# Scoring once per superblock with a deeper ring of hidden slots, and the attention spread split into two 64-column matmuls per pair

A Trainium2 kernel in raw Bass, reviewed for correctness before it was run.

## The reference

~~~python
import numpy as np
import jax
import jax.numpy as jnp
def _softmax(x, axis=-1):
    return jax.nn.softmax(x, axis=axis)
def _gelu(x):
    return jax.nn.gelu(x, approximate=True)
def _silu(x):
    return jax.nn.silu(x)
def _sigmoid(x):
    return jax.nn.sigmoid(x)
def _layernorm(x, axis=-1, eps=1e-05):
    m = jnp.mean(x, axis=axis, keepdims=True)
    v = jnp.var(x, axis=axis, keepdims=True)
    return (x - m) / jnp.sqrt(v + eps)
def _scatter_add(tgt, idx, src, axis=0):
    return tgt.at[idx].add(src)
def _segment_sum(src, seg, n):
    return jax.ops.segment_sum(src, seg, n)
kernel_name = 'mk_rec_standalone_d1_rec_r8_1fd4c3'
def setup_inputs(seed: int=0):
    np.random.seed(seed)
    _w = jnp.asarray
    def _rec_inputs():
        import jax
        import jax.numpy as jnp
        _rk = jax.random.key(seed)
        r_candidate_features = -0.000928989 + 1.00043 * jax.random.normal(jax.random.fold_in(_rk, 1), (512, 128), jnp.float32)
        r_history_features = -7.74141e-05 + 0.99993 * jax.random.normal(jax.random.fold_in(_rk, 2), (512, 200, 128), jnp.float32)
        r_history_length = jax.random.randint(jax.random.fold_in(_rk, 3), (512,), 1, 201, jnp.int32)
        return (r_candidate_features, r_history_features, r_history_length)
    r_candidate_features, r_history_features, r_history_length = _rec_inputs()
    def _L0_rec_setup():
        import jax, jax.numpy as jnp
        import numpy as np
        B, S, F, E, A = (1024, 200, 128, 64, 64)
        H1, H2, H3 = (128, 64, 32)
        EPS = 1e-05
        def _bn(x, g, be, m, v):
            return (x - m) * jax.lax.rsqrt(v + EPS) * g + be
        key = jax.random.key(seed)
        ks = jax.random.split(key, 24)
        w = lambda k, shape: jax.random.normal(k, shape, dtype=jnp.float32) * 0.05
        inp = {'candidate_features': jax.random.normal(ks[0], (B, F), dtype=jnp.float32), 'history_features': jax.random.normal(ks[1], (B, S, F), dtype=jnp.float32), 'history_length': jax.random.randint(ks[2], (B,), 1, S + 1, dtype=jnp.int32), 'Wi': w(ks[3], (F, E)), 'bi': jnp.zeros((E,), jnp.float32), 'Wq': w(ks[4], (E, A)), 'Wk': w(ks[5], (E, A)), 'Wv': w(ks[6], (A,)), 'W1': w(ks[7], (3 * E, H1)), 'b1': jnp.zeros((H1,), jnp.float32), 'g1': jnp.ones((H1,), jnp.float32), 'be1': jnp.zeros((H1,), jnp.float32), 'm1': w(ks[8], (H1,)), 'v1': jax.random.uniform(ks[9], (H1,), jnp.float32, 0.5, 1.5), 'W2': w(ks[10], (H1, H2)), 'b2': jnp.zeros((H2,), jnp.float32), 'g2': jnp.ones((H2,), jnp.float32), 'be2': jnp.zeros((H2,), jnp.float32), 'm2': w(ks[11], (H2,)), 'v2': jax.random.uniform(ks[12], (H2,), jnp.float32, 0.5, 1.5), 'W3': w(ks[13], (H2, H3)), 'b3': jnp.zeros((H3,), jnp.float32), 'g3': jnp.ones((H3,), jnp.float32), 'be3': jnp.zeros((H3,), jnp.float32), 'm3': w(ks[14], (H3,)), 'v3': jax.random.uniform(ks[15], (H3,), jnp.float32, 0.5, 1.5), 'Wo': w(ks[16], (H3, 1)), 'bo': jnp.zeros((1,), jnp.float32)}
        return inp
    _L0_rec_all = _L0_rec_setup()
    _L0_rec_in = {k: v for k, v in _L0_rec_all.items() if k in ('Wi', 'bi', 'Wq', 'Wk', 'Wv', 'W1', 'b1', 'g1', 'be1', 'm1', 'v1', 'W2', 'b2', 'g2', 'be2', 'm2', 'v2', 'W3', 'b3', 'g3', 'be3', 'm3', 'v3', 'Wo', 'bo')}
    del _L0_rec_all
    return {'r_candidate_features': r_candidate_features, 'r_history_features': r_history_features, 'r_history_length': r_history_length, 'L0_rec_Wi': _L0_rec_in['Wi'], 'L0_rec_bi': _L0_rec_in['bi'], 'L0_rec_Wq': _L0_rec_in['Wq'], 'L0_rec_Wk': _L0_rec_in['Wk'], 'L0_rec_Wv': _L0_rec_in['Wv'], 'L0_rec_W1': _L0_rec_in['W1'], 'L0_rec_b1': _L0_rec_in['b1'], 'L0_rec_g1': _L0_rec_in['g1'], 'L0_rec_be1': _L0_rec_in['be1'], 'L0_rec_m1': _L0_rec_in['m1'], 'L0_rec_v1': _L0_rec_in['v1'], 'L0_rec_W2': _L0_rec_in['W2'], 'L0_rec_b2': _L0_rec_in['b2'], 'L0_rec_g2': _L0_rec_in['g2'], 'L0_rec_be2': _L0_rec_in['be2'], 'L0_rec_m2': _L0_rec_in['m2'], 'L0_rec_v2': _L0_rec_in['v2'], 'L0_rec_W3': _L0_rec_in['W3'], 'L0_rec_b3': _L0_rec_in['b3'], 'L0_rec_g3': _L0_rec_in['g3'], 'L0_rec_be3': _L0_rec_in['be3'], 'L0_rec_m3': _L0_rec_in['m3'], 'L0_rec_v3': _L0_rec_in['v3'], 'L0_rec_Wo': _L0_rec_in['Wo'], 'L0_rec_bo': _L0_rec_in['bo']}
def reference(r_candidate_features, r_history_features, r_history_length, L0_rec_Wi, L0_rec_bi, L0_rec_Wq, L0_rec_Wk, L0_rec_Wv, L0_rec_W1, L0_rec_b1, L0_rec_g1, L0_rec_be1, L0_rec_m1, L0_rec_v1, L0_rec_W2, L0_rec_b2, L0_rec_g2, L0_rec_be2, L0_rec_m2, L0_rec_v2, L0_rec_W3, L0_rec_b3, L0_rec_g3, L0_rec_be3, L0_rec_m3, L0_rec_v3, L0_rec_Wo, L0_rec_bo):
    import jax
    import jax.numpy as jnp
    def _L0_rec_ref(candidate_features, history_features, history_length, Wi, bi, Wq, Wk, Wv, W1, b1, g1, be1, m1, v1, W2, b2, g2, be2, m2, v2, W3, b3, g3, be3, m3, v3, Wo, bo):
        import jax, jax.numpy as jnp
        import numpy as np
        B, S, F, E, A = (1024, 200, 128, 64, 64)
        H1, H2, H3 = (128, 64, 32)
        EPS = 1e-05
        def _bn(x, g, be, m, v):
            return (x - m) * jax.lax.rsqrt(v + EPS) * g + be
        cand = candidate_features @ Wi + bi
        hist = history_features @ Wi + bi
        qh = cand @ Wq
        kh = hist @ Wk
        hidden = jax.nn.relu(qh[:, None, :] + kh)
        scores = hidden @ Wv
        seq = jnp.arange(hist.shape[1])
        mask = seq[None, :] < history_length[:, None]
        scores = jnp.where(mask, scores, -1000000000.0)
        attn = jax.nn.softmax(scores, axis=1)
        interest = jnp.einsum('bs,bse->be', attn, hist)
        lens = history_length[:, None].astype(hist.dtype)
        avg = jnp.sum(hist * mask[:, :, None], axis=1) / lens
        x = jnp.concatenate([interest, cand, avg], axis=1)
        x = jax.nn.relu(_bn(x @ W1 + b1, g1, be1, m1, v1))
        x = jax.nn.relu(_bn(x @ W2 + b2, g2, be2, m2, v2))
        x = jax.nn.relu(_bn(x @ W3 + b3, g3, be3, m3, v3))
        logits = x @ Wo + bo
        return jax.nn.sigmoid(logits)[:, 0]
    y = _L0_rec_ref(r_candidate_features, r_history_features, r_history_length, L0_rec_Wi, L0_rec_bi, L0_rec_Wq, L0_rec_Wk, L0_rec_Wv, L0_rec_W1, L0_rec_b1, L0_rec_g1, L0_rec_be1, L0_rec_m1, L0_rec_v1, L0_rec_W2, L0_rec_b2, L0_rec_g2, L0_rec_be2, L0_rec_m2, L0_rec_v2, L0_rec_W3, L0_rec_b3, L0_rec_g3, L0_rec_be3, L0_rec_m3, L0_rec_v3, L0_rec_Wo, L0_rec_bo)
    return y
_drawn_inputs = setup_inputs
def setup_inputs(seed=0):
    import zlib
    import numpy as np
    out = dict(_drawn_inputs(seed))
    spreads = {'L0_rec_bi': (0.0, 0.8),
     'L0_rec_b1': (0.0, 2.0),
     'L0_rec_g1': (1.0, 0.6),
     'L0_rec_be1': (0.0, 0.8),
     'L0_rec_b2': (0.0, 2.0),
     'L0_rec_g2': (1.0, 0.6),
     'L0_rec_be2': (0.0, 2.0),
     'L0_rec_b3': (0.0, 2.0),
     'L0_rec_g3': (1.0, 0.6),
     'L0_rec_be3': (0.0, 2.0)}
    factors = {'r_candidate_features': 8.0,
     'r_history_features': 8.0,
     'L0_rec_Wi': 8.0,
     'L0_rec_Wq': 8.0,
     'L0_rec_Wk': 8.0,
     'L0_rec_Wv': 8.0,
     'L0_rec_W1': 8.0,
     'L0_rec_m1': 37.767,
     'L0_rec_v1': 8.0,
     'L0_rec_W2': 8.0,
     'L0_rec_m2': 64.0,
     'L0_rec_v2': 8.0,
     'L0_rec_W3': 8.0,
     'L0_rec_m3': 64.0,
     'L0_rec_v3': 8.0,
     'L0_rec_Wo': 3.724}
    for name, (base, spread) in spreads.items():
        noise = np.random.default_rng([zlib.crc32(name.encode()), seed]).standard_normal(out[name].shape)
        drawn = base * np.exp(spread * noise) if base else spread * noise
        out[name] = jnp.asarray(drawn.astype(out[name].dtype))
    for name, factor in factors.items():
        out[name] = (out[name] * factor).astype(out[name].dtype)
    return out
~~~

## The kernel before

This version passed the check below.

~~~python
from contextlib import ExitStack
import concourse.bass as bass
from concourse import mybir
F32 = mybir.dt.float32
BF16 = mybir.dt.bfloat16
I32 = mybir.dt.int32
ALU = mybir.AluOpType
ACT = mybir.ActivationFunctionType
AX_X = mybir.AxisListType.X
USERS, SEQ, FEAT, EMB = 512, 200, 128, 64
HID1, HID2, HID3 = 128, 64, 32
BN_EPS = 1e-05
MASKED = -1000000000.0
HALF = USERS // 2
QUADS = HALF // 2
QCOLS = 2 * SEQ
BATCHES = HALF // 4
SB_PAIRS = 8
SB_QUADS = SB_PAIRS // 2
SB_BATCHES = SB_PAIRS // 4
SUPERBLOCKS = HALF // SB_PAIRS
BODY_QUADS = 16
BODY_PAIRS = 2 * BODY_QUADS
BODY_BATCHES = BODY_QUADS // 2
BODY_SBS = BODY_QUADS // SB_QUADS
BODIES = QUADS // BODY_QUADS
MLP_PARTS = (slice(0, HALF - BODY_PAIRS), slice(HALF - BODY_PAIRS, HALF))
LOAD_SLOTS = 4
HID_SLOTS = 4
DELAY = 9
COPIES = 3
USER_ROWS = 2 * SB_BATCHES
PARAM_COLS = {}
_at = 0
for _name, _width in (("wi", EMB), ("wiT", FEAT), ("wk", EMB), ("wq", EMB), ("bi", 1), ("wv", 1),
                      ("keep1", 1), ("keep2", 1), ("w1", 3 * HID1), ("w2", HID2), ("w3", HID3), ("wo", 1),
                      ("bo", 1), ("b", 3), ("g", 3), ("be", 3), ("m", 3), ("v", 3)):
    PARAM_COLS[_name] = (_at, _width)
    _at += _width
PARAMS = _at
EARLY = PARAM_COLS["w1"][0]
def build(nc, hist_dram, cand_dram, params_dram, lens_dram, out_dram):
    with ExitStack() as ctx:
        def sb(name, shape, dt=F32):
            return ctx.enter_context(nc.sbuf_tensor(name, shape, dt))
        def psum(name, shape):
            return ctx.enter_context(nc.psum_tensor(name, shape, F32))
        def sem(name):
            return ctx.enter_context(nc.semaphore(name))
        params = sb("params", [128, PARAMS])
        def param(name, rows=slice(0, 128)):
            at, width = PARAM_COLS[name]
            return params[rows, at:at + width]
        history = sb("history", [128, LOAD_SLOTS, 2, 4, SEQ])
        candT = sb("candT", [128, USERS])
        lens_raw = sb("lens_raw", [128, HALF + SUPERBLOCKS], I32)
        lens = sb("lens", [128, HALF + SUPERBLOCKS])
        pair_len = lens[:, 0:HALF]
        row_len = lens[:, HALF:HALF + SUPERBLOCKS]
        wik = sb("wik", [128, EMB])
        wv_rows = sb("wv_rows", [128, SB_BATCHES, 32])
        cand = sb("cand", [128, HALF])
        query = sb("query", [128, HALF])
        query_now = sb("query_now", [128, BODY_PAIRS])
        len_now = sb("len_now", [128, BODY_PAIRS])
        rowlen_now = sb("rowlen_now", [128, BODY_SBS])
        item = sb("item", [128, SEQ])
        spread = sb("spread", [128, SB_PAIRS, 2, EMB], BF16)
        hidden = sb("hidden", [128, HID_SLOTS, QCOLS])
        kept = sb("kept", [128, BODY_QUADS, 2, SEQ])
        scratch = sb("scratch", [128, 2, 2, SEQ])
        valid = sb("valid", [128, SEQ], I32)
        scores = sb("scores", [128, SEQ])
        neg_max = sb("neg_max", [128, 1])
        weights = sb("weights", [128, SEQ])
        weight_sum = sb("weight_sum", [128, 1])
        inv_sum = sb("inv_sum", [128, 1])
        part_a = sb("part_a", [128, SEQ], BF16)
        part_b = sb("part_b", [128, SEQ], BF16)
        attn = sb("attn", [128, SEQ])
        rest = sb("rest", [128, SEQ])
        parts = sb("parts", [128, 2, SEQ], BF16)
        sum_now = sb("sum_now", [128, BODY_PAIRS])
        interest_now = sb("interest_now", [128, BODY_PAIRS])
        hist_sum = sb("hist_sum", [128, HALF])
        interest = sb("interest", [128, HALF])
        average = sb("average", [128, HALF])
        inv_len = sb("inv_len", [128, HALF])
        count = sb("count", [128, HALF])
        bn_scale = sb("bn_scale", [128, 3])
        bn_shift = sb("bn_shift", [128, 3])
        bn_power = sb("bn_power", [128, 3])
        x1 = sb("x1", [HID1, 2, HALF])
        x2 = sb("x2", [HID2, 2, HALF])
        x3 = sb("x3", [HID3, 2, HALF])
        result = sb("result", [1, 2, HALF])
        key_ps = psum("key_ps", [128, 2, 512])
        hist_ps = psum("hist_ps", [128, 2, 512])
        score_ps = psum("score_ps", [128, 2, 512])
        attn_ps = psum("attn_ps", [128, 2, 512])
        w1 = param("w1").rearrange("p (c n) -> p c n", c=3)
        z1, z2, z3, z4 = (score_ps[0:n, 0, :].rearrange("p (h n) -> p h n", h=2) for n in (HID1, HID2, HID3, 1))
        early_landed = sem("early_landed")
        late_landed = sem("late_landed")
        cand_landed = sem("cand_landed")
        lens_landed = sem("lens_landed")
        batch_landed = [sem(f"batch_landed{i}") for i in range(LOAD_SLOTS)]
        first_quad_landed = sem("first_quad_landed")
        item_made = sem("item_made")
        spread_made = sem("spread_made")
        wv_steps = sem("wv_steps")
        wv_ready = sem("wv_ready")
        lens_ready = sem("lens_ready")
        wik_product = sem("wik_product")
        wik_ready = sem("wik_ready")
        cand_product = sem("cand_product")
        cand_ready = sem("cand_ready")
        query_product = sem("query_product")
        query_ready = sem("query_ready")
        query_staged = sem("query_staged")
        len_staged = sem("len_staged")
        rowlen_staged = sem("rowlen_staged")
        key_ready = sem("key_ready")
        hist_ready = sem("hist_ready")
        relu_done = sem("relu_done")
        masked_summed = sem("masked_summed")
        batch_scored = sem("batch_scored")
        mask_ready = sem("mask_ready")
        scores_taken = sem("scores_taken")
        max_ready = sem("max_ready")
        exp_done = sem("exp_done")
        inv_ready = sem("inv_ready")
        split_steps = sem("split_steps")
        parts_ready = sem("parts_ready")
        attn_spread = sem("attn_spread")
        attn_summed = sem("attn_summed")
        sums_stored = sem("sums_stored")
        bn_steps = sem("bn_steps")
        bn_ready = sem("bn_ready")
        mean_steps = sem("mean_steps")
        features_ready = sem("features_ready")
        z1_ready = sem("z1_ready")
        x1_ready = sem("x1_ready")
        z2_ready = sem("z2_ready")
        x2_ready = sem("x2_ready")
        z3_ready = sem("z3_ready")
        x3_ready = sem("x3_ready")
        z4_ready = sem("z4_ready")
        result_ready = sem("result_ready")
        result_stored = sem("result_stored")
        block = ctx.enter_context(nc.Block())
        def wait(eng, semaphore, value):
            if not isinstance(value, int) or value > 0:
                eng.wait_ge(semaphore, value)
        def wait_apart(eng, *waits):
            waits = [(s, v if isinstance(v, int) else eng.to_reg(v)) for s, v in waits]
            eng.wait_ge(lens_ready, 1)
            for semaphore, value in waits:
                wait(eng, semaphore, value)
        @block.sync
        def _(sp):
            def load(t, batch):
                wait(sp, hist_ready, 2 * (BODY_BATCHES * t + batch - LOAD_SLOTS + 1))
                slot = batch % LOAD_SLOTS
                sp.dma_start(history[:, slot, :, :, :].rearrange("f h p s -> f (h p s)"),
                             hist_dram[bass.ds(BODY_BATCHES * t + batch, 1), :, :].rearrange("a f c -> (a f) c"))\
                  .then_inc(batch_landed[slot], 16)
            first = hist_dram[0, :, :].rearrange("f (h p s) -> f h p s", h=2, p=4)
            sp.dma_start(params[:, 0:EARLY], params_dram[:, 0:EARLY]).then_inc(early_landed, 16)
            sp.dma_start(history[:, 0, :, 0:2, :], first[:, :, 0:2, :]).then_inc(first_quad_landed, 16)
            sp.dma_start(candT[:, :], cand_dram).then_inc(cand_landed, 16)
            sp.dma_start(history[:, 0, :, 2:4, :], first[:, :, 2:4, :]).then_inc(batch_landed[0], 16)
            sp.dma_start(lens_raw[:, :], lens_dram).then_inc(lens_landed, 16)
            for batch in range(1, BODY_BATCHES):
                load(0, batch)
                if batch == LOAD_SLOTS - 1:
                    sp.dma_start(params[:, EARLY:PARAMS], params_dram[:, EARLY:PARAMS]).then_inc(late_landed, 16)
            with sp.Fori(1, BODIES) as t:
                for batch in range(BODY_BATCHES):
                    load(t, batch)
            sp.wait_ge(result_ready, 2)
            sp.dma_start(out_dram.rearrange("(a n) -> a n", a=1), result[:, :, :].rearrange("a h n -> a (h n)")).then_inc(result_stored, 16)
            sp.wait_ge(result_stored, 16)
        @block.gpsimd
        def _(pool):
            pool.iota(item[:, :], pattern=[[1, SEQ]], base=0, channel_multiplier=0,
                      allow_small_or_imprecise_dtypes=True).then_inc(item_made, 1)
            pool.memset(wv_rows[:, :, :], 0.0).then_inc(wv_steps, 1)
            pool.wait_ge(wv_steps, 1)
            wv_view = wv_rows[:, :, :].rearrange("p k (c u) -> p k c u", u=USER_ROWS)
            for h in range(2):
                v = wv_view[64 * h:64 * h + 64, :, 0:COPIES, :]
                pool.affine_select(out=v, in_=v, compare_op=ALU.not_equal, fill=1.0, base=h,
                                   pattern=[[2, SB_BATCHES], [0, COPIES], [-1, USER_ROWS]],
                                   channel_multiplier=0).then_inc(wv_steps, 1)
            pool.wait_ge(wv_steps, 3)
            pool.wait_ge(early_landed, 16)
            pool.tensor_scalar(wv_rows[:, :, :], wv_rows[:, :, :], param("wv"), None, ALU.mult).then_inc(wv_ready, 1)
            flat = spread[:, :, :, :].rearrange("p (k q) h e -> p k q (h e)", q=4)
            pool.memset(spread[:, :, :, :], 0.0).then_inc(spread_made, 1)
            for copy in range(COPIES):
                for h in range(2):
                    v = flat[:, :, :, EMB * h:EMB * h + EMB]
                    if h == 0:
                        pool.wait_ge(spread_made, 2 * copy + 1)
                    pool.affine_select(out=v, in_=v, compare_op=ALU.not_equal, fill=1.0,
                                       base=-USER_ROWS * copy - h, pattern=[[-2, SB_BATCHES], [-32, 4], [0, EMB]],
                                       channel_multiplier=1).then_inc(spread_made, 1)
            pool.wait_ge(lens_ready, 1)
            def prepare(t, j):
                superblock = BODY_SBS * t + j
                wait_apart(pool, (exp_done, superblock))
                if j == 0:
                    wait(pool, mask_ready, 2 * superblock)
                    pool.tensor_copy(rowlen_now[:, :], row_len[:, bass.ds(superblock, BODY_SBS)]).then_inc(rowlen_staged, 1)
                pool.memset(scores[:, :], MASKED).then_inc(mask_ready, 1)
                wait_apart(pool, (rowlen_staged, t + 1))
                pool.tensor_scalar(valid[:, :], item[:, :], rowlen_now[:, j:j + 1], None,
                                   ALU.is_lt).then_inc(mask_ready, 1)
            def split(t, j):
                superblock = BODY_SBS * t + j
                done = 4 * superblock
                wait_apart(pool, (inv_ready, superblock + 1), (parts_ready, superblock))
                pool.tensor_scalar(attn[:, :], weights[:, :], inv_sum[:, 0:1], 1.0,
                                   ALU.mult, ALU.mult).then_inc(split_steps, 1)
                pool.tensor_scalar(part_a[:, :], weights[:, :], inv_sum[:, 0:1], param("keep1"),
                                   ALU.mult, ALU.mult).then_inc(split_steps, 1)
                wait(pool, split_steps, done + 2)
                pool.tensor_tensor(rest[:, :], attn[:, :], part_a[:, :], ALU.subtract).then_inc(split_steps, 1)
                wait_apart(pool, (split_steps, done + 3))
                pool.tensor_scalar(part_b[:, :], rest[:, :], param("keep2"), 1.0,
                                   ALU.mult, ALU.mult).then_inc(split_steps, 1)
                wait(pool, split_steps, done + 4)
                wait(pool, attn_spread, SB_QUADS * (superblock - 1))
                pool.tensor_tensor(parts[:, j % 2, :], rest[:, :], part_b[:, :],
                                   ALU.subtract).then_inc(parts_ready, 1)
            def body(t, last=False):
                for j in range(BODY_SBS):
                    if last and j == BODY_SBS - 1:
                        return
                    split(t, j)
                    if j < BODY_SBS - 1:
                        prepare(t, j + 1)
                    else:
                        prepare(t + 1, 0)
            prepare(0, 0)
            pool.wait_ge(late_landed, 16)
            pool.memset(bn_power[:, :], -0.5).then_inc(bn_steps, 1)
            pool.tensor_scalar(bn_scale[:, :], param("v"), BN_EPS, None, ALU.add).then_inc(bn_steps, 1)
            pool.tensor_tensor(bn_shift[:, :], param("b"), param("m"), ALU.subtract).then_inc(bn_steps, 1)
            pool.wait_ge(bn_steps, 3)
            pool.tensor_tensor(bn_scale[:, :], bn_scale[:, :], bn_power[:, :], ALU.pow).then_inc(bn_steps, 1)
            pool.wait_ge(bn_steps, 4)
            pool.tensor_tensor(bn_scale[:, :], bn_scale[:, :], param("g"), ALU.mult).then_inc(bn_steps, 1)
            pool.wait_ge(bn_steps, 5)
            pool.tensor_tensor(bn_shift[:, :], bn_shift[:, :], bn_scale[:, :], ALU.mult).then_inc(bn_steps, 1)
            pool.wait_ge(bn_steps, 6)
            pool.tensor_tensor(bn_shift[:, :], bn_shift[:, :], param("be"), ALU.add).then_inc(bn_ready, 1)
            body(0)
            with pool.Fori(1, BODIES - 1) as t:
                body(t)
            body(BODIES - 1, True)
        @block.scalar
        def _(act):
            def relu_quad(t, r):
                g = BODY_QUADS * t + r
                wait(act, key_ready, g + 1)
                if not (isinstance(g, int) and g < HID_SLOTS):
                    wait(act, batch_scored, BODY_BATCHES * t + (r - HID_SLOTS) // 2 + 1)
                for u in range(2):
                    act.activation(hidden[:, r % HID_SLOTS, u * SEQ:(u + 1) * SEQ],
                                   key_ps[:, r % 2, u * SEQ:(u + 1) * SEQ], ACT.Relu,
                                   bias=query_now[:, 2 * r + u:2 * r + u + 1]).then_inc(relu_done, 1)
            def exponent(s):
                wait(act, max_ready, s + 1)
                wait(act, split_steps, 4 * s)
                act.activation(weights[:, :], scores[:, :], ACT.Exp, bias=neg_max[:, 0:1],
                               accum_out=weight_sum[:, 0:1]).then_inc(exp_done, 1)
            def body(t):
                wait(act, relu_done, BODY_PAIRS * t)
                act.activation(query_now[:, :], query[:, bass.ds(BODY_PAIRS * t, BODY_PAIRS)],
                               ACT.Copy).then_inc(query_staged, 1)
                wait(act, query_staged, t + 1)
                for r in range(BODY_QUADS):
                    relu_quad(t, r)
                    if r % SB_QUADS == 1 and (r > 1 or not (isinstance(t, int) and t == 0)):
                        exponent(BODY_SBS * t + r // SB_QUADS - 1)
            def mlp_stage(n, stage):
                pairs = MLP_PARTS[n]
                if stage == 1:
                    act.wait_ge(bn_ready, 1)
                    act.wait_ge(z1_ready, 2 * (n + 1))
                    act.activation(x1[:, :, pairs], z1[:, :, pairs], ACT.Relu, bias=bn_shift[:, 0:1],
                                   scale=bn_scale[:, 0:1]).then_inc(x1_ready, 1)
                if stage == 2:
                    act.wait_ge(z2_ready, n + 1)
                    act.activation(x2[:, :, pairs], z2[:, :, pairs], ACT.Relu, bias=bn_shift[0:HID2, 1:2],
                                   scale=bn_scale[0:HID2, 1:2]).then_inc(x2_ready, 1)
                if stage == 3:
                    act.wait_ge(z3_ready, n + 1)
                    act.activation(x3[:, :, pairs], z3[:, :, pairs], ACT.Relu, bias=bn_shift[0:HID3, 2:3],
                                   scale=bn_scale[0:HID3, 2:3]).then_inc(x3_ready, 1)
                if stage == 4:
                    act.wait_ge(z4_ready, n + 1)
                    act.activation(result[:, :, pairs], z4[:, :, pairs], ACT.Sigmoid,
                                   bias=param("bo", slice(0, 1))).then_inc(result_ready, 1)
            act.wait_ge(query_ready, 2)
            body(0)
            with act.Fori(1, BODIES) as t:
                body(t)
            mlp_stage(0, 1)
            exponent(SUPERBLOCKS - 1)
            mlp_stage(0, 2)
            for stage in (3, 4):
                mlp_stage(0, stage)
            for stage in range(1, 5):
                mlp_stage(1, stage)
        @block.tensor
        def _(pe):
            pe.wait_ge(early_landed, 16)
            pe.matmul(attn_ps[:, 0, 0:EMB], param("wiT", slice(0, EMB)), param("wk", slice(0, EMB)),
                      start=True, stop=True).then_inc(wik_product, 1)
            pe.wait_ge(cand_landed, 16)
            for h in range(2):
                pe.matmul(attn_ps[64 * h:64 * h + 64, 1, 0:HALF], param("wi"), candT[:, h * HALF:(h + 1) * HALF],
                          start=True, stop=True).then_inc(cand_product, 1)
            def queries():
                pe.wait_ge(cand_ready, 1)
                for h in range(2):
                    rows = slice(64 * h, 64 * h + 64)
                    pe.matmul(score_ps[rows, h, 0:HALF], param("wq", rows), cand[rows, :], start=True, stop=False)
                    pe.matmul(score_ps[rows, h, 0:HALF], param("wk", rows),
                              param("bi", rows).broadcast_to([64, HALF]), start=False, stop=True).then_inc(query_product, 1)
            def project(t, r):
                g = BODY_QUADS * t + r
                batch, pair = r // 2, 2 * (r % 2)
                slot = batch % LOAD_SLOTS
                if isinstance(t, int) and t == 0 and r == 0:
                    pe.wait_ge(first_quad_landed, 16)
                elif r % 2 == 0 or (isinstance(t, int) and t == 0 and r == 1):
                    wait(pe, batch_landed[slot], 16 * (BODY_BATCHES // LOAD_SLOTS * t + batch // LOAD_SLOTS + 1))
                items = [history[:, slot, h, pair:pair + 2, :].rearrange("f p s -> f (p s)") for h in range(2)]
                wait(pe, relu_done, 2 * (g - 2) + 2)
                pe.matmul(key_ps[0:64, r % 2, 0:QCOLS], wik[:, :], items[0], start=True, stop=True)
                pe.matmul(key_ps[64:128, r % 2, 0:QCOLS], wik[:, :], items[1], start=True, stop=True).then_inc(key_ready, 1)
                wait(pe, masked_summed, 2 * (g - 2) + 2)
                pe.matmul(hist_ps[0:64, r % 2, 0:QCOLS], param("wi"), items[0], start=True, stop=True)
                pe.matmul(hist_ps[64:128, r % 2, 0:QCOLS], param("wi"), items[1], start=True, stop=True).then_inc(hist_ready, 1)
            def score(t, r):
                first_quad = (r - 2) % BODY_QUADS
                k = first_quad // 2 % SB_BATCHES
                bank = first_quad // SB_QUADS % 2
                superblock = BODY_SBS * t + (r - 2) // SB_QUADS
                wait(pe, relu_done, 2 * (BODY_QUADS * t + r))
                if k == 0:
                    wait(pe, scores_taken, superblock - 1)
                for q in range(4):
                    quad = first_quad + q // 2
                    product = pe.matmul(score_ps[32 * q:32 * q + 32, bank, 0:SEQ], wv_rows[:, k, :],
                                        hidden[:, quad % HID_SLOTS, (q % 2) * SEQ:(q % 2 + 1) * SEQ],
                                        start=(k == 0), stop=(k == SB_BATCHES - 1))
                product.then_inc(batch_scored, 1)
            def spread_attn(t, r):
                at = r - DELAY
                quad = at % BODY_QUADS
                if quad % SB_QUADS == 0:
                    wait(pe, parts_ready, BODY_SBS * t + at // SB_QUADS + 1)
                wait(pe, attn_summed, 2 * (BODY_QUADS * t + at - 2) + 2)
                for u in range(2):
                    pair = 2 * (quad % SB_QUADS) + u
                    product = pe.matmul(attn_ps[:, quad % 2, u * SEQ:(u + 1) * SEQ],
                                        spread[:, pair, :, :].rearrange("p h e -> p (h e)"),
                                        parts[:, quad // SB_QUADS % 2, :], start=True, stop=True)
                product.then_inc(attn_spread, 1)
            def mlp_stage(n, stage):
                pairs = MLP_PARTS[n]
                if stage == 0:
                    pe.wait_ge(late_landed, 16)
                    pe.wait_ge(features_ready, n + 1)
                    pe.wait_ge(scores_taken, SUPERBLOCKS - 1)
                    wait(pe, result_ready, n)
                if stage == 1:
                    pe.wait_ge(z1_ready, 2 * n + 1)
                if stage < 2:
                    rows = slice(64 * stage, 64 * stage + 64)
                    for c, x in enumerate((interest, cand, average)):
                        product = pe.matmul(z1[:, stage, pairs], w1[rows, c, :], x[rows, pairs],
                                            start=(c == 0), stop=(c == 2), skip_group_check=True)
                    product.then_inc(z1_ready, 1)
                if stage == 2:
                    pe.wait_ge(x1_ready, n + 1)
                    pe.matmul(z2[:, :, pairs], param("w2"), x1[:, :, pairs], start=True, stop=True).then_inc(z2_ready, 1)
                if stage == 3:
                    pe.wait_ge(x2_ready, n + 1)
                    pe.matmul(z3[:, :, pairs], param("w3", slice(0, HID2)), x2[:, :, pairs],
                              start=True, stop=True).then_inc(z3_ready, 1)
                if stage == 4:
                    pe.wait_ge(x3_ready, n + 1)
                    pe.matmul(z4[:, :, pairs], param("wo", slice(0, HID3)), x3[:, :, pairs],
                              start=True, stop=True).then_inc(z4_ready, 1)
            def body(t, last=False):
                for r in range(BODY_QUADS):
                    started = not isinstance(t, int) or BODY_QUADS * t + r >= 2
                    first = isinstance(t, int) and t == 0
                    project(t, r)
                    if first and r == 0:
                        queries()
                    if first and r == 2:
                        pe.wait_ge(wv_ready, 1)
                    if first and r == DELAY:
                        pe.wait_ge(spread_made, 1 + 2 * COPIES)
                    if r % 2 == 0 and started:
                        score(t, r)
                    if not isinstance(t, int) or BODY_QUADS * t + r >= DELAY:
                        spread_attn(t, r)
                    if last and r >= BODY_QUADS - 2:
                        mlp_stage(0, r - BODY_QUADS + 2)
            pe.wait_ge(wik_ready, 1)
            body(0)
            with pe.Fori(1, BODIES - 1) as t:
                body(t)
            body(BODIES - 1, last=True)
            score(BODIES, 0)
            for r in range(DELAY):
                spread_attn(BODIES, r)
                if r in (0, 1, 3):
                    mlp_stage(0, 2 + (r + 1) // 2)
            for stage in range(5):
                mlp_stage(1, stage)
        @block.vector
        def _(dve):
            dve.wait_ge(wik_product, 1)
            dve.tensor_copy(wik[:, :], attn_ps[:, 0, 0:EMB]).then_inc(wik_ready, 1)
            dve.wait_ge(early_landed, 16)
            dve.wait_ge(cand_product, 2)
            dve.tensor_scalar(cand[:, :], attn_ps[:, 1, 0:HALF], param("bi"), None, ALU.add).then_inc(cand_ready, 1)
            dve.wait_ge(lens_landed, 16)
            dve.tensor_copy(lens[:, :], lens_raw[:, :]).then_inc(lens_ready, 1)
            dve.wait_ge(query_product, 2)
            for h in range(2):
                rows = slice(64 * h, 64 * h + 64)
                dve.tensor_copy(query[rows, :], score_ps[rows, h, 0:HALF]).then_inc(query_ready, 1)
            dve.wait_ge(item_made, 1)
            dve.wait_ge(lens_ready, 1)
            dve.tensor_scalar(count[:, :], pair_len, float(SEQ), 0.0, ALU.min, ALU.max).then_inc(mean_steps, 1)
            def masked_sum(t, r):
                wait(dve, hist_ready, BODY_QUADS * t + r + 1)
                for u in range(2):
                    col = 2 * r + u
                    dve.scalar_tensor_tensor(out=kept[:, r, u, :], in0=item[:, :], scalar=len_now[:, col:col + 1],
                                             in1=hist_ps[:, r % 2, u * SEQ:(u + 1) * SEQ], op0=ALU.is_lt, op1=ALU.mult,
                                             accum_out=sum_now[:, col:col + 1]).then_inc(masked_summed, 1)
            def attended_sum(t, r):
                at = r - DELAY
                quad = at % BODY_QUADS
                wait(dve, attn_spread, BODY_QUADS * t + at + 1)
                wait(dve, attn_summed, 2 * (BODY_QUADS * t + at - 1))
                for u in range(2):
                    col = 2 * quad + u
                    dve.tensor_tensor_reduce(scratch[:, quad % 2, u, :], attn_ps[:, quad % 2, u * SEQ:(u + 1) * SEQ],
                                             kept[:, quad, u, :], 1.0, 0.0, ALU.mult, ALU.add,
                                             interest_now[:, col:col + 1]).then_inc(attn_summed, 1)
            def maximum(s, bank):
                wait_apart(dve, (batch_scored, SB_BATCHES * (s + 1)), (mask_ready, 2 * (s + 1)))
                dve.copy_predicated(scores[:, :], valid[:, :], score_ps[:, bank, 0:SEQ]).then_inc(scores_taken, 1)
                wait(dve, scores_taken, s + 1)
                dve.reduce_max(neg_max[:, 0:1], scores[:, :], AX_X, negate=True).then_inc(max_ready, 1)
            def invert(s):
                wait(dve, exp_done, s + 1)
                dve.reciprocal(inv_sum[:, 0:1], weight_sum[:, 0:1]).then_inc(inv_ready, 1)
            def store_interest(t, stored=sums_stored):
                wait(dve, attn_summed, BODY_PAIRS * (t + 1))
                dve.tensor_scalar(interest[:, bass.ds(BODY_PAIRS * t, BODY_PAIRS)], interest_now[:, :], param("bi"),
                                  None, ALU.add).then_inc(stored, 1)
            def mean(n):
                pairs = MLP_PARTS[n]
                dve.wait_ge(mean_steps, 2 + n)
                dve.wait_ge(sums_stored, 2 * BODIES - 2 + n)
                dve.scalar_tensor_tensor(out=average[:, pairs], in0=count[:, pairs], scalar=param("bi"),
                                         in1=hist_sum[:, pairs], op0=ALU.mult, op1=ALU.add).then_inc(mean_steps, 1)
                dve.wait_ge(mean_steps, 3 + n)
                dve.tensor_tensor(average[:, pairs], average[:, pairs], inv_len[:, pairs],
                                  ALU.mult).then_inc(features_ready if n == 0 else mean_steps, 1)
            def body(t, last=False):
                started = not (isinstance(t, int) and t == 0)
                wait(dve, sums_stored, 2 * t - 1)
                dve.tensor_copy(len_now[:, :], pair_len[:, bass.ds(BODY_PAIRS * t, BODY_PAIRS)]).then_inc(len_staged, 1)
                wait(dve, len_staged, t + 1)
                for r in range(BODY_QUADS):
                    j = r // SB_QUADS - 1
                    if r % SB_QUADS == 1 and (started or j >= 0):
                        maximum(BODY_SBS * t + j, j % 2)
                    if r % SB_QUADS == 2 and (started or j >= 0):
                        invert(BODY_SBS * t + j)
                    masked_sum(t, r)
                    if not started and r == SB_QUADS:
                        dve.reciprocal(inv_len[:, :], pair_len).then_inc(mean_steps, 1)
                    if last and r == DELAY:
                        mean(0)
                    if started and r == DELAY:
                        wait(dve, sums_stored, 2 * t)
                    if started or r >= DELAY:
                        attended_sum(t, r)
                    if started and r == DELAY - 1:
                        store_interest(t - 1)
                wait(dve, masked_summed, BODY_PAIRS * (t + 1))
                dve.tensor_copy(hist_sum[:, bass.ds(BODY_PAIRS * t, BODY_PAIRS)], sum_now[:, :]).then_inc(sums_stored, 1)
            body(0)
            with dve.Fori(1, BODIES - 1) as t:
                body(t)
            body(BODIES - 1, last=True)
            mean(1)
            maximum(SUPERBLOCKS - 1, 1)
            attended_sum(BODIES, 0)
            invert(SUPERBLOCKS - 1)
            dve.wait_ge(parts_ready, SUPERBLOCKS - 1)
            dve.wait_ge(inv_ready, SUPERBLOCKS)
            dve.tensor_scalar(attn[:, :], weights[:, :], inv_sum[:, 0:1], None, ALU.mult).then_inc(split_steps, 1)
            dve.tensor_scalar(part_a[:, :], weights[:, :], inv_sum[:, 0:1], param("keep1"),
                              ALU.mult, ALU.mult).then_inc(split_steps, 1)
            dve.wait_ge(split_steps, 4 * SUPERBLOCKS - 2)
            dve.tensor_tensor(rest[:, :], attn[:, :], part_a[:, :], ALU.subtract).then_inc(split_steps, 1)
            dve.wait_ge(split_steps, 4 * SUPERBLOCKS - 1)
            dve.tensor_scalar(part_b[:, :], rest[:, :], param("keep2"), None, ALU.mult).then_inc(split_steps, 1)
            dve.wait_ge(split_steps, 4 * SUPERBLOCKS)
            dve.wait_ge(attn_spread, SB_QUADS * (SUPERBLOCKS - 2))
            dve.tensor_tensor(parts[:, (BODY_SBS - 1) % 2, :], rest[:, :], part_b[:, :],
                              ALU.subtract).then_inc(parts_ready, 1)
            for r in range(1, DELAY):
                attended_sum(BODIES, r)
            dve.wait_ge(mean_steps, 5)
            store_interest(BODIES - 1, features_ready)
def kernel(**inputs):
    import numpy as np
    import concourse.bacc as bacc
    from concourse.bass_utils import run_bass_kernel_spmd
    take = {name: np.ascontiguousarray(value) for name, value in inputs.items()}
    hist = take["r_history_features"].reshape(2, BATCHES, 4, SEQ, FEAT).transpose(1, 4, 0, 2, 3)
    hist = np.ascontiguousarray(hist).reshape(BATCHES, FEAT, 2 * 4 * SEQ)
    cand = np.ascontiguousarray(take["r_candidate_features"].T)
    length = take["r_history_length"]
    lens = np.zeros((128, HALF + SUPERBLOCKS), length.dtype)
    lens[0:64, 0:HALF] = length[0:HALF]
    lens[64:128, 0:HALF] = length[HALF:USERS]
    rows = length.reshape(2, SUPERBLOCKS, SB_BATCHES, 4).transpose(3, 2, 0, 1).reshape(4, USER_ROWS, SUPERBLOCKS)
    row_view = lens[:, HALF:].reshape(4, 32, SUPERBLOCKS)
    for copy in range(COPIES):
        row_view[:, USER_ROWS * copy:USER_ROWS * (copy + 1)] = rows
    lens[:, HALF:] = row_view.reshape(128, SUPERBLOCKS)
    params = np.zeros((128, PARAMS), np.float32)
    def put(name, value, column=0, halves=1):
        at = PARAM_COLS[name][0] + column
        value = value.reshape(value.shape[0], -1)
        n, width = value.shape
        for h in range(halves):
            params[64 * h:64 * h + n, at:at + width] = value
    put("wi", take["L0_rec_Wi"])
    put("wiT", take["L0_rec_Wi"].T)
    for name, source in (("wk", "Wk"), ("wq", "Wq"), ("bi", "bi"), ("wv", "Wv")):
        put(name, take[f"L0_rec_{source}"], halves=2)
    row_copy = np.arange(128) % 32 // USER_ROWS
    put("keep1", (row_copy >= 1).astype(np.float32))
    put("keep2", (row_copy >= 2).astype(np.float32))
    for c in range(3):
        put("w1", take["L0_rec_W1"][EMB * c:EMB * (c + 1)], c * HID1, halves=2)
    put("w2", take["L0_rec_W2"])
    put("w3", take["L0_rec_W3"])
    put("wo", take["L0_rec_Wo"])
    put("bo", take["L0_rec_bo"])
    for layer in range(3):
        for name in ("b", "g", "be", "m", "v"):
            put(name, take[f"L0_rec_{name}{layer + 1}"], layer)
    nc = bacc.Bacc("TRN2", target_bir_lowering=False, num_devices=1)
    arrays = {"history_dram": hist, "candidates_dram": cand, "parameters_dram": params, "lengths_dram": lens}
    aps = [nc.dram_tensor(name, a.shape, mybir.dt.from_np(a.dtype), kind="ExternalInput").ap()
           for name, a in arrays.items()]
    out = nc.dram_tensor("probability", (USERS,), F32, kind="ExternalOutput").ap()
    build(nc, *aps, out)
    return run_bass_kernel_spmd(nc, [arrays], core_ids=[0]).results[0]["probability"]
~~~

## The change

The tensor engine now scores four quads together, once per superblock, instead of two quads at every even step. The hidden ring grows from four slots to eight so that the scalar engine can fill one superblock while another is being scored. One semaphore, `scored`, counts superblocks and serves both the ring and the maximum. The attention spread is issued as two matmuls of 64 output partitions each, in place of one of 128.

~~~diff
--- before.py
+++ after.py
@@ -25,9 +25,9 @@
 BODY_SBS = BODY_QUADS // SB_QUADS
 BODIES = QUADS // BODY_QUADS
 MLP_PARTS = (slice(0, HALF - BODY_PAIRS), slice(HALF - BODY_PAIRS, HALF))
 LOAD_SLOTS = 4
-HID_SLOTS = 4
+HID_SLOTS = 8
 DELAY = 9
 COPIES = 3
 USER_ROWS = 2 * SB_BATCHES
 PARAM_COLS = {}
@@ -123,9 +123,9 @@
         key_ready = sem("key_ready")
         hist_ready = sem("hist_ready")
         relu_done = sem("relu_done")
         masked_summed = sem("masked_summed")
-        batch_scored = sem("batch_scored")
+        scored = sem("scored")
         mask_ready = sem("mask_ready")
         scores_taken = sem("scores_taken")
         max_ready = sem("max_ready")
         exp_done = sem("exp_done")
@@ -264,10 +264,11 @@
         def _(act):
             def relu_quad(t, r):
                 g = BODY_QUADS * t + r
                 wait(act, key_ready, g + 1)
-                if not (isinstance(g, int) and g < HID_SLOTS):
-                    wait(act, batch_scored, BODY_BATCHES * t + (r - HID_SLOTS) // 2 + 1)
+                if r % SB_QUADS == 0:
+                    wait(act, scored, (BODY_QUADS * t + r - HID_SLOTS) // SB_QUADS + 1 if isinstance(t, int)
+                         else BODY_SBS * t + (r - HID_SLOTS) // SB_QUADS + 1)
                 for u in range(2):
                     act.activation(hidden[:, r % HID_SLOTS, u * SEQ:(u + 1) * SEQ],
                                    key_ps[:, r % 2, u * SEQ:(u + 1) * SEQ], ACT.Relu,
                                    bias=query_now[:, 2 * r + u:2 * r + u + 1]).then_inc(relu_done, 1)
@@ -346,32 +347,31 @@
                 wait(pe, masked_summed, 2 * (g - 2) + 2)
                 pe.matmul(hist_ps[0:64, r % 2, 0:QCOLS], param("wi"), items[0], start=True, stop=True)
                 pe.matmul(hist_ps[64:128, r % 2, 0:QCOLS], param("wi"), items[1], start=True, stop=True).then_inc(hist_ready, 1)
             def score(t, r):
-                first_quad = (r - 2) % BODY_QUADS
-                k = first_quad // 2 % SB_BATCHES
+                first_quad = (r - SB_QUADS) % BODY_QUADS
                 bank = first_quad // SB_QUADS % 2
-                superblock = BODY_SBS * t + (r - 2) // SB_QUADS
                 wait(pe, relu_done, 2 * (BODY_QUADS * t + r))
-                if k == 0:
-                    wait(pe, scores_taken, superblock - 1)
-                for q in range(4):
-                    quad = first_quad + q // 2
-                    product = pe.matmul(score_ps[32 * q:32 * q + 32, bank, 0:SEQ], wv_rows[:, k, :],
-                                        hidden[:, quad % HID_SLOTS, (q % 2) * SEQ:(q % 2 + 1) * SEQ],
-                                        start=(k == 0), stop=(k == SB_BATCHES - 1))
-                product.then_inc(batch_scored, 1)
+                wait(pe, scores_taken, BODY_SBS * t + r // SB_QUADS - 2)
+                for k in range(SB_BATCHES):
+                    for q in range(4):
+                        quad = first_quad + 2 * k + q // 2
+                        product = pe.matmul(score_ps[32 * q:32 * q + 32, bank, 0:SEQ], wv_rows[:, k, :],
+                                            hidden[:, quad % HID_SLOTS, (q % 2) * SEQ:(q % 2 + 1) * SEQ],
+                                            start=(k == 0), stop=(k == SB_BATCHES - 1))
+                product.then_inc(scored, 1)
             def spread_attn(t, r):
                 at = r - DELAY
                 quad = at % BODY_QUADS
                 if quad % SB_QUADS == 0:
                     wait(pe, parts_ready, BODY_SBS * t + at // SB_QUADS + 1)
                 wait(pe, attn_summed, 2 * (BODY_QUADS * t + at - 2) + 2)
                 for u in range(2):
                     pair = 2 * (quad % SB_QUADS) + u
-                    product = pe.matmul(attn_ps[:, quad % 2, u * SEQ:(u + 1) * SEQ],
-                                        spread[:, pair, :, :].rearrange("p h e -> p (h e)"),
-                                        parts[:, quad // SB_QUADS % 2, :], start=True, stop=True)
+                    for h in range(2):
+                        product = pe.matmul(attn_ps[64 * h:64 * h + 64, quad % 2, u * SEQ:(u + 1) * SEQ],
+                                            spread[:, pair, h, :], parts[:, quad // SB_QUADS % 2, :],
+                                            start=True, stop=True)
                 product.then_inc(attn_spread, 1)
             def mlp_stage(n, stage):
                 pairs = MLP_PARTS[n]
                 if stage == 0:
@@ -399,18 +399,18 @@
                     pe.matmul(z4[:, :, pairs], param("wo", slice(0, HID3)), x3[:, :, pairs],
                               start=True, stop=True).then_inc(z4_ready, 1)
             def body(t, last=False):
                 for r in range(BODY_QUADS):
-                    started = not isinstance(t, int) or BODY_QUADS * t + r >= 2
+                    started = not isinstance(t, int) or BODY_QUADS * t + r >= SB_QUADS
                     first = isinstance(t, int) and t == 0
                     project(t, r)
                     if first and r == 0:
                         queries()
-                    if first and r == 2:
+                    if first and r == SB_QUADS:
                         pe.wait_ge(wv_ready, 1)
                     if first and r == DELAY:
                         pe.wait_ge(spread_made, 1 + 2 * COPIES)
-                    if r % 2 == 0 and started:
+                    if r % SB_QUADS == 0 and started:
                         score(t, r)
                     if not isinstance(t, int) or BODY_QUADS * t + r >= DELAY:
                         spread_attn(t, r)
                     if last and r >= BODY_QUADS - 2:
@@ -460,9 +460,9 @@
                     dve.tensor_tensor_reduce(scratch[:, quad % 2, u, :], attn_ps[:, quad % 2, u * SEQ:(u + 1) * SEQ],
                                              kept[:, quad, u, :], 1.0, 0.0, ALU.mult, ALU.add,
                                              interest_now[:, col:col + 1]).then_inc(attn_summed, 1)
             def maximum(s, bank):
-                wait_apart(dve, (batch_scored, SB_BATCHES * (s + 1)), (mask_ready, 2 * (s + 1)))
+                wait_apart(dve, (scored, s + 1), (mask_ready, 2 * (s + 1)))
                 dve.copy_predicated(scores[:, :], valid[:, :], score_ps[:, bank, 0:SEQ]).then_inc(scores_taken, 1)
                 wait(dve, scores_taken, s + 1)
                 dve.reduce_max(neg_max[:, 0:1], scores[:, :], AX_X, negate=True).then_inc(max_ready, 1)
             def invert(s):
~~~

## The check

The check is the build for the chip, then a run in the instruction-level simulator with its race detector on. The run must end, and the outputs must be finite and agree with the reference within bounds. The ways it can end:

A. it passes
B. a data race: two accesses to the same memory (SBUF, PSUM or DRAM) that nothing orders, a PSUM bank conflict among them
C. a semaphore race: a wait that different increments can meet, or an increment or clear that is not ordered with a wait and can change what the wait sees
D. deadlock or hang: instructions wait on each other for ever, whether the build finds the cycle, the simulator stops, or the run times out
E. NaN or inf turns up in an output or on the way
F. wrong values: finite, but they differ from the reference by more than the check allows
G. a read of memory that was never written or still holds another tile's data, or an access out of bounds
H. the build refuses the kernel: no space, an operand or instruction that the hardware rules do not allow, or a check of the builder such as low-precision accumulation
I. the chip stops the program with an error

## The review, before the run

**Hidden ring (highest risk).** ACT writes slot `r % HID_SLOTS`, PE reads `quad % HID_SLOTS`, and 16 % 8 == 0, so both agree across bodies.
- ACT waits only at `r % SB_QUADS == 0`. Quads g..g+3 overwrite quads g-8..g-5, which are exactly superblock (g-8)/4, so `scored` must reach (g-8)/4 + 1.
- For t = 0 the values at r = 0, 4, 8, 12 are -1, 0, 1, 2, and the first two are skipped correctly.
- In the loop they are 4t-1, 4t, 4t+1, 4t+2. At t = 1, r = 0 this is 3, which covers superblock 2 (quads 8..11), the old owners of slots 0..3.
- The three quads without a wait follow in ACT program order.

**Relu to score.** `wait(pe, relu_done, 2 * (BODY_QUADS * t + r))` covers all quads below r, with two increments per quad. At r = 4 it needs 8, so quads 0..3 are ready. The closing `score(BODIES, 0)` needs 256, the total count.

**Score banks.** Superblock s = 4t + r/4 - 1 uses bank s % 2.
- The wait `BODY_SBS * t + r // SB_QUADS - 2` equals s - 1, so s-2 has been taken from that bank.
- DVE reads the other bank meanwhile.
- The last call has first_quad 12, bank 1 and wait 30, which matches `maximum(SUPERBLOCKS - 1, 1)`.
- The query products also sit in `score_ps`. DVE's copies precede `query_ready`, which ACT awaits before any relu, so the first score is ordered behind them.

**Accumulation.** For each q, k = 0 starts and k = 1 stops. The four groups occupy different 32-partition quadrants, so no start clears another group's written-bits. The increment sits on the eighth matmul, and PE matmuls finish in order. `first_quad + 2 * k + q // 2` keeps the old mapping of pair to score row.

**Maximum.** `(scored, s + 1)` replaces twice that count of batches. The score that satisfies it is still issued at the same PE step, r % 4 == 0, and DVE waits at r % 4 == 1. No use of `batch_scored` remains.

**Deadlock.** PE `project(r)` needs relu r-2, and the score at r needs relu r-1. ACT at quad 4m needs superblock m-2, which PE scored at step 4(m-1). ACT's `exponent` at r % 4 == 1 needs DVE's maximum, which needs the score at r % 4 == 0, and that needs earlier relus and an earlier `scores_taken`. No cycle appears, and the removed mid-superblock score only loosens PE.

**MLP overlap.** `mlp_stage(0, 0)` at r = 14 overwrites bank 0. Superblock 30 lives there, is scored at r = 12 and is taken at DVE r = 13. PE waits for `scores_taken` at 31. Superblock 31 goes to bank 1 after stages 0 and 1, so it is disjoint from z1..z4.

**Attention spread (deserves the least trust).** `attn_ps[64 * h:64 * h + 64, ...]` takes `spread[:, pair, h, :]`, a [128, 64] bf16 operand. The old flattened stationary columns were (h e), so output row 64h+e is unchanged.
- `project` already uses the shape K = 128, M = 64 at start partitions 0 and 64, though in fp32.
- Every matmul is its own start/stop group, and a cleared bit leaves data intact, so the second u does no harm to the first.
- The increment follows the last of four matmuls, and DVE waits for it. PE reuses a bank only after `attn_summed` covers quad at-2.
- `parts` is released by the same final increment.

**Start of the run.** `wv_ready` is awaited at r = 4 before the first score. `spread_made` at 7 is awaited at r = 9 before the first spread.

**Space.** `hidden` grows by 6400 bytes to 12800 per partition. The total is roughly 100 KB, far below the limit. PSUM stays at eight banks.

**Numerics.** The same products are summed in the same k order, so precision does not move.

Chances: A 93%, B 2%, C 1%, D 1%, E 0.5%, F 1%, G 0.5%, H 0.8%, I 0.2%.
Forecast: A.

## The result

The version passed the check.

## Which parts matter

Each of these was run through the same check:

- the change without its part at lines 371 to 403 (from `product = pe.matmul(attn_ps[:, quad % 2, u * SEQ:(u + 1) * SEQ],`) of the kernel before: passed the check

## Why

**What moved in time.** Before the change, the two batches of superblock m were scored at PE steps 4m+2 and 4m+4. Now both are scored at step 4m+4, where the second already stood. `maximum` therefore finds its superblock complete at the same step as before. Only the first batch's hidden slots are held longer.

**Counts of `scored`.** Body 0 calls `score` at r = 4, 8 and 12. The seven later bodies call it four times each, and `score(BODIES, 0)` once. That makes 3 + 28 + 1 = 32, which is the most that `(scored, s + 1)` asks for. Keeping the old factor `SB_BATCHES * (s + 1)` would have hung the kernel (not run):
- In code order, DVE's `maximum(0)` stands before `masked_sum(0, 5)`. PE's `project(0, 7)` stands before the second score, at r = 8.
- DVE would wait there for `scored` 2, held by that second score.
- PE would wait in `project(0, 7)` for `masked_summed` 12, held by `masked_sum(0, 5)`.

**Hidden ring.** ACT's wait at r % 4 == 0 asks for superblock g/4 - 2, the old owner of the four slots. In body 0 the values are -1, 0, 1, 2. In a loop trip they are 4t-1 to 4t+2. A value two too high would have hung (not run). ACT at quad 8 would need the score at step 12, while PE's `project(0, 10)`, which stands before it, needs quad 8's relu. A value too low is less clear. ACT also waits `key_ready, g + 1`, and that key matmul stands in PE order after the score that frees the slots. Whether the `scored` wait on ACT is needed at eight slots is not run.

**Hidden data for PE.** `wait(pe, relu_done, 2 * (BODY_QUADS * t + r))` asks for 8 at r = 4, so quads 0 to 3 are written. Two increments per quad make the count exact.

**Score banks.** Superblock s uses bank s % 2 and waits for `scores_taken` s - 1, so superblock s - 2 has left that bank. At t = 1, r = 0 this is superblock 3, bank 1, wait 2. The closing call uses bank 1, while the z tiles lie in bank 0. `mlp_stage(0, 0)` waits for `SUPERBLOCKS - 1`, so superblock 30 has been taken from bank 0 first.

**Accumulation.** The four groups of a bank are interleaved as k = 0 for every q, then k = 1, the same order as before, but now within one step. Each q writes its own 32 partitions. On trn2 a start clears written-bits only in its bank and quadrants (the Trainium skill, PSUM — Partial Sum Buffer), so no group loses its partial sum.

**Attention spread.** `spread[:, pair, h, :]` holds columns 64h to 64h+63 of the old flattened operand, and its output starts at partition 64h. Each output row keeps its value. The single increment follows the fourth matmul.

**The run with a part left out.** Leaving out lines 371 to 403 restores the 128-column spread and the old `started` test, and it also passed. So in this check the split is harmless but not needed for correctness. The two `started` tests agree in effect: at t = 0, with r % 4 == 0, `>= 2` and `>= SB_QUADS` both first admit r = 4.

**Not settled.** No run isolates the ring size or the new semaphore. By the code, four slots with the same wait formula would also make progress, because ACT at quad 4 would need only the score at step 4. That is not run. Nothing shown says whether either half of the change saves time.

## On a chip

No chip run is shown. The interleaved accumulation groups rest on the trn2 zero-region measurements of the Trainium skill's page PSUM — Partial Sum Buffer, which also says that a mistake there gives wrong numbers and no error, so outputs on a chip would have to be compared with the reference.

## The review in hindsight

The forecast of A was right. The deciding steps were numeric: the ring waits "-1, 0, 1, 2" and "4t-1, 4t, 4t+1, 4t+2", and the bank wait "equals s - 1, so s-2 has been taken from that bank". Checking the last call (bank 1, wait 30) against `maximum(SUPERBLOCKS - 1, 1)` closed the tail.

The review put its least trust in the attention spread. The run without that part passed as well, so the split neither broke the kernel nor was needed by the rest. Its argument that "output row 64h+e is unchanged" holds.

Two points could have been sharper. It did not total the increments of `scored` (32) against the largest wait, although its per-step values imply the match. It also named no guard of the ring besides the ACT wait. The key matmul awaited through `key_ready` already stands after the freeing score in PE order, so a wait value slightly too low would have been less dangerous than the review's ranking suggests.

## What to carry to other kernels

When a semaphore changes from counting batches to counting superblocks, total its increments over the prologue, every loop trip and the tail, and compare the total with every waiter's largest value. When work is merged into a later step, check whether its last piece already stood there, and recount the buffers held longer and the waits that the earlier pieces used to meet. When groups are interleaved in one PSUM bank on trn2, check that each keeps to its own 32-partition quadrants, because a start clears the written-bits of the quadrants it writes.
